# A change to a kernel

A Trainium2 kernel in raw Bass. Each change is traced through the code before it is run; then its result is given, and at the end why.

## The inputs

From the reference program:

~~~python
kernel_name = 'mk_decoder_postln_d1_seqx_r4_f02ba1'
~~~

The reference program's inputs, by name, type and shape:

~~~text
x: float32 [16, 256, 256]
ctx_1024: float32 [16, 256, 256]
itok_BxSx2_0_63: int32 [16, 256, 2]
L0_attn_qkv_weight: float32 [768, 256]
L0_attn_proj_weight: float32 [256, 256]
L0_attn_proj_bias: float32 [256]
L0_xattn_Wq: float32 [256, 256]
L0_xattn_Wk: float32 [256, 256]
L0_xattn_Wv: float32 [256, 256]
L0_xattn_Wo: float32 [256, 256]
L0_xattn_bo: float32 [256]
L0_ffn_U1: float32 [256, 64]
L0_ffn_V1: float32 [64, 1024]
L0_ffn_b1: float32 [1024]
L0_ffn_U2: float32 [1024, 64]
L0_ffn_V2: float32 [64, 256]
L0_ffn_b2: float32 [256]
~~~

## The kernel

This version passes the check below. Parts that the changes do not touch are left out, as marked.

~~~python
from contextlib import ExitStack
import numpy as np
import concourse.bass as bass
from concourse import mybir
F32 = mybir.dt.float32
F32R = mybir.dt.float32r
F16 = mybir.dt.float16
I32 = mybir.dt.int32
U32 = mybir.dt.uint32
ALU = mybir.AluOpType
ACT = mybir.ActivationFunctionType
AX = mybir.AxisListType
P = 128
B, T, C = 16, 256, 256
TT = T // P
CC = C // P
# ... lines 17 to 22 left out
NB = 3
# ... lines 24 to 44 left out
def wait(eng, sem, value):
    if not isinstance(value, int) or value > 0:
        eng.wait_ge(sem, value)
def build(nc, a):
    ctx = ExitStack()
    with ctx:
# ... lines 51 to 79 left out
        cos_t, sin_t = (tables[:, i * B * T // 2:(i + 1) * B * T // 2].bitcast(F16) for i in range(2))
# ... lines 81 to 103 left out
        y1 = sb("y1", [P, TT, C])
# ... lines 105 to 107 left out
        mr1 = sb("mr1", [P, TT])
        nm1 = sb("nm1", [P, TT])
        nm2 = sb("nm2", [P, TT])
        rs1 = sb("rs1", [P, TT])
        x1_tm = sb("x1_tm", [P, TT, C])
        x1b = sb("x1b", [P, NB, TT, C])
        x1_fm = parts("x1_fm", [P, CC, T])
        k16 = sb("k16", [P, CC, T], F16)
        q16 = sb("q16", [P, CC, T], F16)
        rot, k_rot = sb("rot", [P, CC, T], F16), sb("k_rot", [P, CC, T], F16)
        q_cos, k_cos = sb("q_cos", [P, CC, T], F16), sb("k_cos", [P, CC, T], F16)
        q_sin, k_sin = sb("q_sin", [P, CC, T], F16), sb("k_sin", [P, CC, T], F16)
# ... lines 120 to 151 left out
        FR = [pb(f"FR{i}", [P, 512]) for i in range(2)]
        BK = [pb(f"BK{i}", [P, 512]) for i in range(2)]
# ... lines 154 to 164 left out
        s_k_placed = [[sem(f"s_k_placed{i}_{e}") for e in range(2)] for i in range(NB)]
        s_k_const = sem("s_k_const")
        s_q_placed = [sem(f"s_q_placed{i}") for i in range(NB)]
# ... lines 168 to 174 left out
        s_x_hi, s_xs, s_c_hi, s_cs = map(sem, ("s_x_hi", "s_xs", "s_c_hi", "s_cs"))
# ... lines 176 to 181 left out
        s_q1_mm, s_kv1_mm, s_k2_mm, s_v2_mm, s_vk_mm, s_lin_mm = map(
            sem, ("s_q1_mm", "s_kv1_mm", "s_k2_mm", "s_v2_mm", "s_vk_mm", "s_lin_mm"))
# ... lines 184 to 187 left out
        s_q1_ev, s_kv1_ev, s_k2_ev, s_v2_ev, s_vk_ev, s_lin_ev = map(
            sem, ("s_q1_ev", "s_kv1_ev", "s_k2_ev", "s_v2_ev", "s_vk_ev", "s_lin_ev"))
        s_lint_ev, s_proj_ev, s_x1t_ev, s_q2_ev = map(sem, ("s_lint_ev", "s_proj_ev", "s_x1t_ev", "s_q2_ev"))
# ... lines 191 to 195 left out
        s_q_part, s_k_part = sem("s_q_part"), sem("s_k_part")
# ... lines 197 to 205 left out
        s_mr1 = sem("s_mr1")
        s_xb, s_x1, s_x1b, s_x2, s_x2b, s_y = map(sem, ("s_xb", "s_x1", "s_x1b", "s_x2", "s_x2b", "s_y"))
        s_apart = sem("s_apart")
        def wait_apart(eng, sem, value):
            wait(eng, sem, value)
            eng.sem_inc(s_apart, 1)
        N_W_REST = 5
        N_K_DMA, N_Q_DMA = 4, 2
        def on(i):
            return 0 <= i < B
        LAST = B - 1
# ... lines 217 to 227 left out
        N_DVE_LO = 6
        SA, SB = SC
# ... lines 230 to 235 stand in the diff
                wait(sp, s_xs, m - 1)
                sp.dma_start(x_fm[:, m % 2], a["x_fm"][m]).then_inc(s_x_fm[m % 2], 16)
            def load_x_tm(m):
                wait(sp, s_proj_ev, m - 1)
                sp.dma_start(x_tm[:, m % 2], a["x_tm"][m]).then_inc(s_x_tm[m % 2], 16)
            def load_c(m):
                wait(sp, s_cs, m - 1)
                sp.dma_start(c_fm[:, m % 2], a["c_fm"][m]).then_inc(s_c_fm[m % 2], 16)
            def place_k(n):
                sp.wait_ge(s_k_rope, n + 1)
                wait(sp, s_s2_mm, NQ * (n - 2))
                for e in range(2):
                    for s in range(2):
                        for f in range(2):
                            src, dst = PR * (e + 2 * s) + D2 * f, TR * s + D2 * f
                            sp.dma_start(
                                k_blk[n % NB][dst:dst + D2].rearrange("p (c e) f t -> p c e f t", e=2)[:, :, e, f],
                                k_rope[src:src + D2]).then_inc(s_k_placed[n % NB][e], 16)
            def place_q(n):
                sp.wait_ge(s_q_rope, n + 1)
                grp = q_grp[n % NB][:].rearrange("p (c e) t -> p e c t", e=2)
                for s in range(2):
                    src, dst = TR * s + PR, TR * s
                    sp.dma_start(grp[dst:dst + PR, 1], grp[src:src + PR, 0]).then_inc(s_q_placed[n % NB], 16)
            def stage_in(k, dst, name):
                sp.dma_start(dst, a[name]).then_inc(s_stage[k], 16)
            for c in range(2):
                sp.dma_start(pos[64 * c:64 * c + 64], a["pos"][c].unsqueeze(0).broadcast_to([4, B, T])
# ... lines 264 to 276 left out
            sp.wait_ge(s_k_zeros, NB)
# ... lines 278 to 292 left out
            def tables_in(lo, hi, done):
                for i, dst in enumerate((cos_t, sin_t)):
                    sp.dma_start(dst[:, lo:hi], a["rope"][i].rearrange("c h f n -> (c h f) n")[:, lo:hi].unsqueeze(0)
                                 .broadcast_to([8, D2, hi - lo])).then_inc(done, 16)
# ... lines 297 to 302 left out
            sp.dma_start(b_o2[:], a["b_o2"].unsqueeze(0).broadcast_to([P, C])).then_inc(s_b_o2, 16)
# ... lines 304 to 311 left out
            place_q(0)
# ... lines 313 to 318 left out
            sp.dma_start(b_ff2[:], a["b_ff2"].unsqueeze(0).broadcast_to([P, C])).then_inc(s_b_ff2, 16)
            tables_of_pair(0)
            load_x_tm(3)
            place_q(1)
            for b in range(B):
                if on(b + 4):
                    load_x_fm(b + 4)
                if on(b + 3):
# ... lines 327 to 336 stand in the diff
                    load_x_tm(b + 4)
            def fetch(i, h):
# ... lines 339 to 349 left out
            sp.wait_ge(s_proj_ev, B)
# ... lines 351 to 355 left out
            for h in range(2):
                sp.wait_ge(s_x2_out[h], 16 * (B // 2))
# ... lines 358 to 363 left out
        def _(pool):
            def split_in(m, src, dst, loaded, used, s_hi, s_lo):
                pool.wait_ge(loaded[m % 2], 16 * (m // 2 + 1))
                for done, count in used:
                    wait(pool, done, count)
                hi, lo, x = flat(dst[0][:]), flat(dst[1][:]), flat(src[:, m % 2])
                pool.tensor_scalar(hi, x, 1.0, 0.0, ALU.mult, ALU.add).then_inc(s_hi, 1)
                pool.wait_ge(s_hi, m + 1)
                pool.tensor_tensor(lo, x, hi.bitcast(F32), ALU.subtract).then_inc(s_lo, 1)
            def split_x(m):
                split_in(m, x_fm, xs_fm, s_x_fm, ((s_kv1_mm, 2 * m), (s_q1_mm, m)), s_x_hi, s_xs)
            def split_c(m):
                split_in(m, c_fm, cs_fm, s_c_fm, ((s_v2_mm, m), (s_k2_mm, m)), s_c_hi, s_cs)
            def residual_bias(m):
                pool.wait_ge(s_x_tm[m % 2], 16 * (m // 2 + 1))
                if m == 0:
# ... lines 380 to 406 stand in the diff
                                   ALU.add).then_inc(s_q_rope, 1)
            def att_scale(p):
                pool.wait_ge(s_rden2, p + 1)
                out = flat(lin_tm[:]).rearrange("p (q b u d) -> p q b u d", q=2, b=T // HP, u=2)
                for half in range(2):
                    part = slice(2 * half, 2 * half + 2)
                    pool.tensor_tensor(out[:, :, :, half], o_tok[:, part, :, 0:D2],
                                       rden2[:, part].unsqueeze(3).broadcast_to([P, 2, T // HP, D2]), ALU.mult
                                       ).then_inc(s_att_ev, 1)
            def att_lo(p):
                pool.wait_ge(s_att_hi, p + 1)
                pool.wait_ge(s_att_raw, p + 1)
                pool.tensor_tensor(flat(att_fm[1][:]), flat(att_raw[:]), flat(att_fm[0][:]).bitcast(F32), ALU.subtract
                                   ).then_inc(s_attt_ev, 1)
            def rstd1(n):
                if n == 0:
                    pool.wait_ge(s_half, 1)
                pool.wait_ge(s_ve1, 2 * n + 2)
                pool.tensor_tensor(rs1[:], ve1[:], minus_half[:], ALU.pow).then_inc(s_rs1, 1)
                pool.wait_ge(s_rs1, n + 1)
                pool.tensor_tensor(mr1[:], nm1[:], rs1[:], ALU.mult).then_inc(s_mr1, 1)
            def residual2(n):
                pool.wait_ge(s_x1, 2 * n + 2)
                if n == 0:
                    pool.wait_ge(s_b_o2, 16)
                wait(pool, s_wo_ev, n - 2)
                pool.tensor_tensor(x1b[:, n % NB], x1_tm[:], b_o2[:].unsqueeze(1).broadcast_to([P, TT, C]),
                                   ALU.add).then_inc(s_x1b, 1)
            def norm2(q):
# ... lines 436 to 438 left out
                wait(pool, s_x2t_mm, q)
                for t in range(TT):
                    pool.tensor_scalar(x2_tm[:, t], y2[:, t], nm2[:, t:t + 1], rs2[:, t:t + 1],
                                       ALU.add, ALU.mult).then_inc(s_x2, 1)
            def keep_x2(q):
# ... lines 444 to 446 left out
                wait(pool, s_x2_out[q % 2], 16 * (q // 2))
                pool.tensor_tensor(x2b[:, q % 2], x2_tm[:],
# ... lines 449 to 474 stand in the diff
            pool.memset(kv1_tm[:], 1.0).then_inc(s_ones, 1)
            for i in range(NB):
                pool.memset(k_blk[i][:].bitcast(F32), 0.0).then_inc(s_k_zeros, 1)
            for i in range(NB):
                pool.memset(v_aug[i][:], 1.0).then_inc(s_v_ones, 1)
            split_x(0)
# ... lines 481 to 486 left out
            split_x(1)
            residual_bias(0)
            split_c(1)
            weights_lo(Q2, s_qo_lo)
            rstd1(0)
            split_x(2)
# ... lines 493 to 498 stand in the diff
            weights_lo(O2, s_qo_lo)
            split_x(3)
            residual2(1)
            weights_lo(V1, s_ff_lo)
            weights_lo(DD2, s_ff_lo)
            residual_bias(2)
# ... lines 505 to 507 left out
            att_scale(LAST - 1)
            att_lo(LAST - 1)
            keep_x2(LAST - 2)
            att_scale(LAST)
            norm2(LAST - 1)
            att_lo(LAST)
# ... lines 514 to 516 left out
            def norm3(i):
                for h in range(2):
# ... lines 519 to 523 left out
                    for t in range(TT):
                        pool.tensor_scalar(y_out[:, h, t], y3[:, h, t], nm3[:, h, t:t + 1], rs3[:, h, t:t + 1],
                                           ALU.add, ALU.mult).then_inc(s_y, 1)
# ... lines 527 to 530 left out
        def _(act):
# ... lines 532 to 536 left out
            act.dma_start(b_p1[:], a["b_p1"].unsqueeze(0).broadcast_to([P, C])).then_inc(s_b_p1, 16)
# ... lines 538 to 546 left out
            act.activation(tab[:, 2], red[:, 0], ACT.Sin, scale=-1.0).then_inc(s_tab, 1)
            act.wait_ge(s_ones, 1)
            def ev_q1(m):
                act.wait_ge(s_q1_mm, m + 1)
                act.activation(q1_fm[:].rearrange("p c t -> p (c t)"), BK[0][:], ACT.Relu).then_inc(s_q1_ev, 1)
            def ev_kv1(m, t, src):
                act.wait_ge(s_kv1_mm, 2 * m + t + 1)
                act.activation(kv1_tm[:, t, :, 0:P], src[:].rearrange("p (c e) -> p c e", e=P),
                               ACT.Relu).then_inc(s_kv1_ev, 1)
            def ev_v2(n, src=BK[0]):
                if n == 0:
                    act.wait_ge(s_v_ones, NB)
                act.wait_ge(s_v2_mm, n + 1)
                act.activation(v_aug[n % NB][:, :, :, 0:D2],
                               src[:].rearrange("p (t h d) -> p t h d", t=TT, h=H2),
                               ACT.Copy).then_inc(s_v2_ev, 1)
            def ev_k2(n, src=FR[0]):
                act.wait_ge(s_k2_mm, n + 1)
                wait(act, s_k_rope, n)
                act.activation(flat(k16[:]), src[:], ACT.Copy).then_inc(s_k2_ev, 1)
            def ev_q2(n, src=FR[0]):
                act.wait_ge(s_q2_mm, n + 1)
                wait(act, s_q_rope, n)
                act.activation(flat(q16[:]), src[:], ACT.Copy).then_inc(s_q2_ev, 1)
            def ev_shift(b):
                act.wait_ge(s_shift_mm, b + 1)
                act.activation(q_grp[b % NB][TR + PR:P], shift_t16[TR + PR:P].unsqueeze(1).broadcast_to([PR, HC, T]),
                               ACT.Copy).then_inc(s_shift_ev, 1)
# ... lines 575 to 586 stand in the diff
                act.activation(flat(att_fm[0][:]), flat(att_raw[:]), ACT.Copy).then_inc(s_att_hi, 1)
            def ev_x1(n, src=FR[0]):
                act.wait_ge(s_x1t_mm, n + 1)
                act.activation(flat(x1_fm[0][:]), src[:], ACT.Copy).then_inc(s_x1_hi, 1)
            def ev_x2t(q):
                act.wait_ge(s_x2t_mm, q + 1)
                act.activation(x2_fm[:].rearrange("p c t -> p (c t)"), FR[1][:], ACT.Copy).then_inc(s_x2t_ev, 1)
            def ev_p(q):
                act.wait_ge(s_p_mm, q + 1)
                wait(act, s_p_ev, q)
                act.activation(p_hi[R:P], FR[1][R:P, 0:T], ACT.Copy).then_inc(s_p_hi, 1)
                act.activation(p_fm[0:R, q * T:(q + 1) * T], FR[1][0:R, 0:T], ACT.Copy).then_inc(s_p_hi, 1)
            def exp_chunk(b, j):
                if b == 0 and j == 0:
                    act.wait_ge(s_tab_out, 16 * 8)
                    act.wait_ge(s_w_lo, N_DVE_LO)
                    act.wait_ge(s_qo_lo, 2)
                    act.wait_ge(s_ff_lo, 2)
                act.wait_ge(s_s2_mm, NQ * b + j + 1)
                wait(act, s_pv_mm, NQ * b + j - 3)
                act.activation(probs[:, j % 4], (SC[j % 2] if b == LAST else SB)[:], ACT.Exp, scale=SCALE).then_inc(s_exp, 1)
            def step(b):
# ... lines 609 to 653 stand in the diff
            weights_hi(P1)
            ev_k2(0, SA0)
            ev_v2(0, SA1)
            weights_hi(Q2)
            ev_kv1(1, 0, SB0)
# ... lines 659 to 665 stand in the diff
            ev_q2(0, SB1)
            weights_hi(O2)
            ev_lint(1)
            act.preload_act_table(ACT.Exp)
            ev_kv1(2, 0, BK[1])
# ... lines 671 to 677 stand in the diff
            ev_lint(2, FR[1])
            def last_step():
                exp_chunk(LAST - 1, 7)
                ev_shift(LAST)
                exp_chunk(LAST, 0)
                exp_chunk(LAST, 1)
                ev_x2t(LAST - 2)
                exp_chunk(LAST, 2)
                exp_chunk(LAST, 3)
                ev_p(LAST - 2)
                exp_chunk(LAST, 4)
                ev_att(LAST - 1)
                exp_chunk(LAST, 5)
                exp_chunk(LAST, 6)
                exp_chunk(LAST, 7)
# ... lines 693 to 697 left out
            def gelu(i, f):
# ... lines 699 to 701 left out
                act.activation(gel[:, f], SC[f % 4 // 2][:].rearrange("p h t -> p (h t)")[
                    :, FB * (f % 2):FB * (f % 2) + FB], ACT.Gelu_apprx_tanh,
                    bias=b_ff1[:, f:f + 1]).then_inc(s_gelu, 1)
# ... lines 705 to 707 left out
            act.wait_ge(s_pv_mm, NQ * B - 2)
            for f in range(4):
                gelu(0, f)
            act.wait_ge(s_pv_mm, NQ * B)
# ... lines 712 to 732 left out
        def _(dve):
# ... lines 734 to 739 left out
            dve.tensor_scalar(ang[:], ang[:], freq[:, 0:1], None, ALU.mult).then_inc(s_ang, 1)
            dve.wait_ge(s_ang, 2)
            for k, quarter in enumerate((0.0, 0.25)):
                ins = dve.tensor_scalar(turns[:, k], ang[:], 1.0 / TWO_PI, quarter, ALU.mult, ALU.add)
# ... lines 744 to 747 left out
            dve.scalar_tensor_tensor(red[:], turns[:], -PI_A, ang[:].unsqueeze(1).broadcast_to([P, 2, T]),
                                     ALU.mult, ALU.add).then_inc(s_ang, 1)
            dve.wait_ge(s_ang, 5)
            dve.scalar_tensor_tensor(red[:], turns[:], -PI_B, red[:], ALU.mult, ALU.add).then_inc(s_ang, 1)
# ... lines 752 to 757 left out
            dve.scalar_tensor_tensor(red[:], turns[:], -PI_C, red[:], ALU.mult, ALU.add).then_inc(s_ang, 1)
# ... lines 759 to 768 left out
            def vk(n, src=FR[1]):
                dve.wait_ge(s_vk_mm, n + 1)
                dve.tensor_tensor(vk_sb[:], src[:, 0:CC * VW].rearrange("p (c e) -> p c e", c=CC),
# ... lines 772 to 779 stand in the diff
                dve.wait_ge(s_lin_den, 3 * n + 3)
                for t in range(TT):
                    for c in range(CC):
                        ins = dve.tensor_tensor(
                            lin_tm[:, t, c * P:(c + 1) * P].rearrange("p (h e) -> p h e", h=G1),
                            den[t][:, c, 0:P].rearrange("p (h e) -> p h e", h=G1),
                            rden1[:, t, c].unsqueeze(2).broadcast_to([P, G1, D1]), ALU.mult)
                    ins.then_inc(s_lin_ev, 1)
# ... lines 788 to 790 left out
            def k_halves(n):
                dve.wait_ge(s_k2_ev, n + 1)
                turn_halves(k_rot, k16, s_k_rot)
            def rope_k_first():
                cos, sin = (t[:, 0:T].unsqueeze(1).broadcast_to([P, CC, T]) for t in (cos_t, sin_t))
                dve.wait_ge(s_tab_first, 32)
                dve.tensor_tensor(k_cos[:], k16[:], cos, ALU.mult).then_inc(s_k_part, 1)
                dve.wait_ge(s_k_rot, 1)
                dve.tensor_tensor(k_sin[:], k_rot[:], sin, ALU.mult).then_inc(s_k_part, 1)
                dve.wait_ge(s_k_part, 2)
                dve.tensor_tensor(k_rope[:], k_cos[:], k_sin[:], ALU.add).then_inc(s_k_rope, 1)
            def q_halves(n):
                dve.wait_ge(s_q2_ev, n + 1)
                turn_halves(rot, q16, s_q_rot)
            def rope_q(n):
                q_halves(n)
                if n == 0:
                    dve.wait_ge(s_q_zeros, NB)
                cos, sin = (t[:, n * T:(n + 1) * T].unsqueeze(1).broadcast_to([P, CC, T]) for t in (cos_t, sin_t))
                dve.tensor_tensor(q_cos[:], q16[:], cos, ALU.mult).then_inc(s_q_part, 1)
                dve.wait_ge(s_q_rot, n + 1)
                dve.tensor_tensor(q_sin[:], rot[:], sin, ALU.mult).then_inc(s_q_part, 1)
            def rope_q_sum(n):
                wait(dve, s_s2_mm, NQ * (n - 2))
                dve.wait_ge(s_q_part, 2 * n + 2)
# ... lines 816 to 821 left out
            def add1(n, src=FR[1]):
                dve.wait_ge(s_proj_mm, n + 1)
                dve.wait_ge(s_xb, n + 1)
                wait(dve, s_x1, 2 * n)
                dve.tensor_tensor(y1[:], src[:].rearrange("p (t c) -> p t c", t=TT), x_tm[:, n % 2], ALU.add
                                  ).then_inc(s_proj_ev, 1)
# ... lines 828 to 835 left out
            def stats1(n):
                stats(y1, (s_proj_ev, n + 1), st1, s_st1, mv1, s_mv1, 2 * n)
                dve.tensor_scalar(ve1[:], mv1[:, :, 1], LN_EPS, None, ALU.add).then_inc(s_ve1, 1)
                dve.tensor_scalar(nm1[:], mv1[:, :, 0], -1.0, None, ALU.mult).then_inc(s_ve1, 1)
# ... lines 840 to 843 left out
            def ev_p(p):
                dve.wait_ge(s_p_hi, 2 * p + 2)
                dve.tensor_tensor(p_fm[R:P, p * T:(p + 1) * T], FR[1][R:P, 0:T], p_hi[R:P].bitcast(F32),
                                  ALU.subtract).then_inc(s_p_ev, 1)
            def row_max(b, c, src=SA):
                t, q = c % TT, S1_GROUPS[c // TT]
                dve.wait_ge(s_s1_mm, NQ * b + c + 1)
                dve.tensor_reduce(nmax[:, t, :, 2 * q:2 * q + 2], src[:].rearrange("p (s f) t -> p s f t", s=2),
                                  AX.X, ALU.max, negate=True).then_inc(s_max, 1)
            def shift(b):
                dve.wait_ge(s_max, NQ * b + NQ)
                dve.tensor_scalar(nmax_c[:], nmax[:], MAX_CLAMP, -MAX_CLAMP, ALU.min, ALU.max).then_inc(s_shift_part, 1)
                dve.wait_ge(s_shift_part, 2 * b + 1)
                src = nmax_c[:].rearrange("p t u h -> p (t u) h")
                out = shift16[:].rearrange("p t (u z h) -> p (t u) z h", u=2, z=NQ)
                dve.tensor_scalar(out[:, :, 6], src, 1.0 / MAX_UNIT, None, ALU.mult).then_inc(s_shift_part, 1)
                dve.wait_ge(s_shift_part, 2 * b + 2)
                dve.scalar_tensor_tensor(out[:, :, 7], out[:, :, 6], -MAX_UNIT, src,
                                         ALU.mult, ALU.add).then_inc(s_shift, 1)
            def ev_shift(b):
                dve.wait_ge(s_shift_mm, b + 1)
                dve.tensor_copy(q_grp[b % NB][PR:2 * PR], shift_t16[PR:2 * PR].unsqueeze(1).broadcast_to([PR, HC, T])
                                ).then_inc(s_shift_ev, 1)
            def turn_pv(b, half):
                dve.wait_ge(s_pv_mm, NQ * b + NQ // 2 * (half + 1))
                dve.transpose(o_tok[:, 2 * half:2 * half + 2].rearrange("p q b r -> p (q b r)"), BK[half][:]
                              ).then_inc((s_pvc_ev, s_pvd_ev)[half], 1)
# ... lines 871 to 874 left out
            def att_turn(p):
                dve.wait_ge(s_att_ev, 2 * p + 2)
                wait(dve, s_attt_ev, p)
                dve.transpose(flat(att_raw[:]), flat(lin_tm[:])).then_inc(s_att_raw, 1)
            def raise_p(i):
                if i == 0:
                    dve.wait_ge(s_q_rope, B)
                    dve.wait_ge(s_k_rope, B)
                dve.wait_ge(s_p_ev, 2 * i + 2)
                dve.tensor_copy(p_up[R:P, i * FB:(i + 1) * FB], p_fm[0:R, i * FB:(i + 1) * FB]).then_inc(s_p_up, 1)
            def add2(p, src=BK[1]):
                dve.wait_ge(s_wo_mm, p + 1)
                dve.wait_ge(s_x1b, p + 1)
                wait(dve, s_x2, 2 * p)
                dve.tensor_tensor(y2[:], src[:].rearrange("p (t c) -> p t c", t=TT), x1b[:, p % NB], ALU.add
                                  ).then_inc(s_wo_ev, 1)
            def stats2(p):
                stats(y2, (s_wo_ev, p + 1), st2, s_st2, mv2, s_mv2, 2 * p)
                dve.tensor_scalar(ve2[:], mv2[:, :, 1], LN_EPS, None, ALU.add).then_inc(s_ve2, 1)
# ... lines 894 to 948 stand in the diff
            k_halves(0)
            lint(0, SA0)
            add1(0, SA1)
            stats1(0)
            rope_k_first()
            vk(1, BK[1])
            k_halves(1)
            ev_x1(0, SB0)
            lin(1)
            rope_q(0)
            rope_q_sum(0)
            lint(1)
            row_max(0, 0)
            add1(1, FR[0])
            row_max(0, 1, SB)
            stats1(1)
            row_max(0, 2)
            vk(2, BK[1])
            row_max(0, 3, SB)
            lin(2, (BK[1], BK[0]))
            ev_x1(1, FR[1])
            row_max(0, 4)
            rope_q(1)
            rope_q_sum(1)
            row_max(0, 5, SB)
            lint(2, FR[1])
            row_max(0, 6)
            row_max(0, 7, SB)
            shift(0)
            for b in range(LAST):
                step(b)
            ev_shift(LAST)
# ... lines 981 to 1001 left out
            def ffn_block(i):
# ... lines 1003 to 1012 left out
                for h in range(2):
                    stats(y3[:, h], (s_y3, 2 * i + h + 1), st3[:, h], s_st3, mv3[:, h], s_mv3, 4 * i + 2 * h)
                    dve.tensor_scalar(ve3[:, h], mv3[:, h, :, 1], LN_EPS, None, ALU.add).then_inc(s_ve3, 1)
                    dve.tensor_scalar(nm3[:, h], mv3[:, h, :, 0], -1.0, None, ALU.mult).then_inc(s_ve3, 1)
            ffn_block(0)
            ev_p(LAST)
# ... lines 1019 to 1022 left out
        def _(pe):
# ... lines 1024 to 1028 left out
            def feature_major(out, w, col, x):
                for o in range(CC):
                    mm = product(out[:, o * T:(o + 1) * T],
                                 lambda i, c: w[i][:, c, col + o * P:col + (o + 1) * P], lambda i, c: x[i][:, c])
                return mm
            def q1(m):
                if m >= 3:
                    pe.wait_ge(s_v2_ev, m - 1)
                feature_major(BK[0], w_q1, 0, xs_fm).then_inc(s_q1_mm, 1)
            def kv1(m, t, out):
                if t == 0:
                    pe.wait_ge(s_xs, m + 1)
                    if m >= 3:
                        pe.wait_ge(s_proj_ev, m)
                product(out[:], lambda i, c: xs_fm[i][:, c, t * P:(t + 1) * P],
                        lambda i, c: w_kv1[i][:, c]).then_inc(s_kv1_mm, 1)
            def kv1_first():
                pe.wait_ge(s_xs, 1)
# ... lines 1047 to 1053 left out
            def project(dst, src, w, t):
                return product(dst[:, t * C:(t + 1) * C], lambda i, c: src[i][:, c, t * P:(t + 1) * P],
                               lambda i, c: w[i][:, c])
# ... lines 1057 to 1063 stand in the diff
                    pe.wait_ge(s_pvc_ev, n - 1)
                for t in range(TT):
                    mm = project(out, cs_fm, w_v2, t)
                mm.then_inc(s_v2_mm, 1)
            def vk(m, out=FR[1]):
                pe.wait_ge(s_kv1_ev, 2 * m + 2)
                for c in range(CC):
                    for t in range(TT):
                        mm = pe.matmul(out[:, c * VW:(c + 1) * VW], kv1_tm[:, t, c, 0:P], kv1_tm[:, t, CC + c],
# ... lines 1073 to 1085 stand in the diff
                mm.then_inc(s_lin_mm, 1)
            def turn(dst, src, done):
# ... lines 1088 to 1095 left out
            def proj1(m, out=FR[1]):
                pe.wait_ge(s_lint_ev, m + 1)
                for t in range(TT):
                    mm = project(out, lin_fm, w_p1, t)
# ... lines 1100 to 1107 stand in the diff
                feature_major(out, w_q2, 0, x1_fm).then_inc(s_q2_mm, 1)
            def scores1(n, c):
                t, q = c % TT, S1_GROUPS[c // TT]
                out = SC[c % 2] if n == 0 else SA
                if n == 0 and c == 0:
                    pe.wait_ge(s_k_const, 16 * 2 * NB)
                if c == 0:
                    pe.wait_ge(s_k_placed[n % NB][0], 16 * N_K_DMA * (n // NB + 1))
                    pe.wait_ge(s_q_rope, n + 1)
                if c == HC:
                    pe.wait_ge(s_k_placed[n % NB][1], 16 * N_K_DMA * (n // NB + 1))
                    pe.wait_ge(s_q_placed[n % NB], 16 * N_Q_DMA * (n // NB + 1))
                wait(pe, s_max, NQ * n + c if n > 0 else c - 1)
                for s in range(2):
                    rows = slice(TR * s, TR * s + SR)
                    mm = pe.matmul(out[:, 2 * s:2 * s + 2].rearrange("p h t -> p (h t)"),
                                   q_grp[n % NB][rows, q, t * P:(t + 1) * P],
                                   k_blk[n % NB][rows, q].rearrange("p f t -> p (f t)"), start=True, stop=True)
                mm.then_inc(s_s1_mm, 1)
            def shift_t(b):
                if b == 0:
                    pe.wait_ge(s_w_rest, 16 * N_W_REST)
                    pe.wait_ge(s_q2_ev, 2)
                pe.wait_ge(s_shift, b + 1)
                if on(b + 2):
                    pe.wait_ge(s_lint_ev, b + 3)
                else:
                    pe.wait_ge(s_q2_ev, B)
                for t in range(TT):
                    mm = pe.transpose(shift_t16[:, t * P:(t + 1) * P], shift16[:, t], ident16[:])
                mm.then_inc(s_shift_mm, 1)
            def scores2(b, j):
                q, t = j // 2, j % 2
                out = SC[j % 2] if b == LAST else SB
                if j == 0:
                    pe.wait_ge(s_shift_ev, 2 * b + 2)
                if b < LAST:
                    wait(pe, s_exp, NQ * b + j)
                elif j > 0:
                    pe.wait_ge(s_exp, NQ * b + j - 1)
                for f in range(2):
                    for s in range(2):
                        rows = slice(TR * s, TR * (s + 1))
                        mm = pe.matmul(out[:, 2 * s + f], k_blk[b % NB][rows, q, f, t * P:(t + 1) * P],
                                       q_grp[b % NB][rows, q], start=True, stop=True)
                mm.then_inc(s_s2_mm, 1)
            def pv(b, j):
                q, t = j // 2, j % 2
                pe.wait_ge(s_exp, NQ * b + j + 1)
                if j == 0:
                    pe.wait_ge(s_v2_ev, min(b + 2, B))
                    if on(b + 3):
                        pe.wait_ge(s_q1_ev, b + 4)
                    if b == LAST:
                        pe.wait_ge(s_pvc_ev, b)
                if j == 4 and b < LAST:
                    wait(pe, s_wo_ev, b)
                elif j == 4:
                    pe.wait_ge(s_pvd_ev, b)
                for k in range(HC):
                    mm = pe.matmul(BK[q // 2][HP * k:HP * (k + 1), (q % 2) * T:(q % 2 + 1) * T],
                                   v_aug[b % NB][:, t, HC * q + k], probs[:, j % 4, k],
                                   start=(t == 0), stop=(t == TT - 1))
                mm.then_inc(s_pv_mm, 1)
            def wo(p, out=BK[1]):
# ... lines 1173 to 1175 left out
                for t in range(TT):
                    mm = project(out, att_fm, w_o2, t)
# ... lines 1178 to 1187 stand in the diff
            def p_ff(q):
                pe.wait_ge(s_x2t_ev, q + 1)
                for c in range(CC):
                    mm = pe.matmul(FR[1][:, 0:T], w_u1[:, c], x2_fm[:, c], start=(c == 0), stop=(c == CC - 1))
# ... lines 1192 to 1266 stand in the diff
            for _ in range(6):
                pe.matmul(BK[1][:], kv1_tm[:, 0, 0, 0:P], kv1_tm[:].rearrange("p t c e -> p (t c e)")[:, 0:512],
# ... lines 1269 to 1273 left out
            k2(0, SA0)
            vk(0, out=BK[1])
            pe.wait_ge(s_w_lo, V2 + 1)
            v2(0, SA1)
            lin(0, 0, FR[0])
            lin(0, 1, FR[1])
            kv1(1, 0, SB0)
            pe.wait_ge(s_early_const, 32)
            pe.wait_ge(s_k2_ev, 1)
            lin_t(0, SA0)
            kv1(1, 1, SB1)
# ... lines 1285 to 1288 left out
            vk(1, out=BK[1])
            k2(1, SA0)
            lin(1, 0, FR[0])
            lin(1, 1, FR[1])
            x1_t(0, SB0)
            v2(1)
            pe.wait_ge(s_qo_lo, 1)
            q2(0, SB1)
# ... lines 1297 to 1299 left out
            pe.wait_ge(s_k2_ev, 2)
            pe.wait_ge(s_proj_ev, 1)
            scores1(0, 0)
            proj1(1, FR[0])
            pe.wait_ge(s_q2_ev, 1)
# ... lines 1305 to 1368 left out
            def v2_ff(i):
                pe.wait_ge(s_qf_ev, i + 1)
                for h in range(2):
                    if not isinstance(i, int) or i > 0:
                        pe.wait_ge(s_y3, 2 * i + h - 1)
                    else:
                        pe.wait_ge((s_pvc_ev, s_wo_ev)[h], B)
# ... lines 1376 to 1389 left out
            pe.wait_ge(s_exp, NQ * B - 1)
# ... lines 1391 to 1464 left out
~~~

## The check

Each version is built for the chip and then run in the instruction-level simulator with its race detector on. The run must end, and the outputs must be finite and agree with the reference within bounds. A version can fail by a data race, a semaphore race, a deadlock, NaN or inf, wrong values, a read of memory that it has not written, or a refusal by the build. The simulator fills memory that was never written with NaN and refuses most reads of bytes that still belong to an earlier tile.

## Change 1, to the kernel above

~~~diff
--- before.py
+++ after.py
@@ -230,6 +230,8 @@
         SA0, SA1, SB0, SB1 = (s[:, 2 * i:2 * i + 2].rearrange("p h t -> p (h t)") for s in SC for i in range(2))
         shift_t16 = FR[0][:].bitcast(F16)[:, 0:T]
         block = ctx.enter_context(nc.Block())
+        def table(t, n):
+            return t[:, n * T:(n + 1) * T].unsqueeze(1).broadcast_to([P, CC, T])
         @block.sync
         def _(sp):
             def load_x_fm(m):
@@ -327,10 +329,10 @@
                     load_c(b + 3)
                 if on(b + 2):
                     place_k(b + 2)
+                if on(b + 2):
+                    place_q(b + 2)
                 if on(b - 2):
                     keep(b - 2)
-                if on(b + 2):
-                    place_q(b + 2)
                 if b % 2 == 0 and on(b + 4):
                     tables_of_pair(b // 2 + 1)
                 if on(b + 4):
@@ -380,27 +382,26 @@
                     pool.wait_ge(s_b_p1, 16)
                 pool.tensor_tensor(x_tm[:, m % 2], x_tm[:, m % 2], b_p1[:].unsqueeze(1).broadcast_to([P, TT, C]),
                                    ALU.add).then_inc(s_xb, 1)
-            def rope_k(n):
-                cos, sin = (t[:, n * T:(n + 1) * T].unsqueeze(1).broadcast_to([P, CC, T]) for t in (cos_t, sin_t))
+            def rope_k_cos(n):
                 if n == 1:
                     pool.wait_ge(s_tab_first, 32)
                 if n >= 2 and n % 2 == 0:
                     pool.wait_ge(s_tab_in[(n // 2 - 1) % 2], 32 * ((n // 2 - 1) // 2 + 1))
                 pool.wait_ge(s_k2_ev, n + 1)
-                pool.tensor_tensor(k_cos[:], k16[:], cos, ALU.mult).then_inc(s_k_part, 1)
+                pool.tensor_tensor(k_cos[:], k16[:], table(cos_t, n), ALU.mult).then_inc(s_k_part, 1)
+            def rope_k(n):
                 pool.wait_ge(s_k_rot, n + 1)
-                pool.tensor_tensor(k_sin[:], k_rot[:], sin, ALU.mult).then_inc(s_k_part, 1)
-                if n >= 1:
-                    for e in range(2):
-                        pool.wait_ge(s_k_placed[(n - 1) % NB][e], 16 * N_K_DMA * ((n - 1) // NB + 1))
+                pool.tensor_tensor(k_sin[:], k_rot[:], table(sin_t, n), ALU.mult).then_inc(s_k_part, 1)
+                for e in range(2):
+                    pool.wait_ge(s_k_placed[(n - 1) % NB][e], 16 * N_K_DMA * ((n - 1) // NB + 1))
                 pool.wait_ge(s_k_part, 2 * n + 2)
                 pool.tensor_tensor(k_rope[:], k_cos[:], k_sin[:], ALU.add).then_inc(s_k_rope, 1)
+            def rope_q_cos(n):
+                pool.wait_ge(s_q2_ev, n + 1)
+                pool.tensor_tensor(q_cos[:], q16[:], table(cos_t, n), ALU.mult).then_inc(s_q_part, 1)
             def rope_q(n):
-                cos, sin = (t[:, n * T:(n + 1) * T].unsqueeze(1).broadcast_to([P, CC, T]) for t in (cos_t, sin_t))
-                pool.wait_ge(s_q2_ev, n + 1)
-                pool.tensor_tensor(q_cos[:], q16[:], cos, ALU.mult).then_inc(s_q_part, 1)
                 pool.wait_ge(s_q_rot, n + 1)
-                pool.tensor_tensor(q_sin[:], rot[:], sin, ALU.mult).then_inc(s_q_part, 1)
+                pool.tensor_tensor(q_sin[:], rot[:], table(sin_t, n), ALU.mult).then_inc(s_q_part, 1)
                 wait(pool, s_s2_mm, NQ * (n - 2))
                 pool.wait_ge(s_q_part, 2 * n + 2)
                 pool.tensor_tensor(q_grp[n % NB][:].rearrange("p (c e) t -> p e c t", e=2)[:, 0], q_cos[:], q_sin[:],
@@ -449,26 +450,29 @@
                                    b_ff2[:].unsqueeze(1).broadcast_to([P, TT, C]), ALU.add).then_inc(s_x2b, 1)
             def step(b):
                 n, m, p, q = b + 2, b + 3, b - 1, b - 2
+                if on(n):
+                    rstd1(n)
                 if on(q):
                     norm2(q)
                 if on(n):
-                    rstd1(n)
+                    rope_k_cos(n)
+                if on(p):
+                    att_scale(p)
+                if on(n):
+                    rope_k(n)
+                    residual2(n)
+                if on(p):
+                    att_lo(p)
+                if on(n):
+                    rope_q_cos(n)
+                if on(m):
+                    residual_bias(m)
                 if on(m + 1):
                     split_x(m + 1)
-                if on(p):
-                    att_scale(p)
-                if on(n):
-                    rope_k(n)
-                if on(p):
-                    att_lo(p)
-                if on(m):
-                    residual_bias(m)
+                if on(n):
+                    rope_q(n)
                 if on(q):
                     keep_x2(q)
-                if on(n):
-                    rope_q(n)
-                if on(n):
-                    residual2(n)
                 if on(m):
                     split_c(m)
             pool.memset(minus_half[:], -0.5).then_inc(s_half, 1)
@@ -493,6 +497,7 @@
             residual2(0)
             residual_bias(1)
             pool.wait_ge(s_q_rope, 1)
+            rope_k_cos(1)
             rope_k(1)
             split_c(2)
             rstd1(1)
@@ -575,12 +580,12 @@
             def ev_lint(m, src=FR[0]):
                 act.wait_ge(s_lint_mm, m + 1)
                 act.activation(flat(lin_fm[0][:]), src[:], ACT.Copy).then_inc(s_lin_hi, 1)
-            def norm1(n):
-                act.wait_ge(s_mr1, n + 1)
-                wait(act, s_x1b, n)
-                for t in range(TT):
-                    act.activation(x1_tm[:, t], y1[:, t], ACT.Identity, bias=mr1[:, t:t + 1],
-                                   scale=rs1[:, t:t + 1]).then_inc(s_x1, 1)
+            def norm1(n, t):
+                if t == 0:
+                    act.wait_ge(s_mr1, n + 1)
+                    wait(act, s_x1b, n)
+                act.activation(x1_tm[:, t], y1[:, t], ACT.Identity, bias=mr1[:, t:t + 1],
+                               scale=rs1[:, t:t + 1]).then_inc(s_x1, 1)
             def ev_att(p):
                 act.wait_ge(s_att_raw, p + 1)
                 wait(act, s_wo_mm, p)
@@ -609,45 +614,40 @@
                 n, m, p, q = b + 2, b + 3, b - 1, b - 2
                 if on(p):
                     exp_chunk(p, 7)
-                if on(b):
-                    ev_shift(b)
+                ev_shift(b)
+                exp_chunk(b, 0)
                 if on(m):
                     ev_kv1(m, 0, FR[1])
-                    ev_q1(m)
-                if on(b):
-                    exp_chunk(b, 0)
+                if on(n):
+                    norm1(n, 0)
                 if on(m):
                     ev_kv1(m, 1, FR[0])
-                if on(b):
-                    exp_chunk(b, 1)
-                if on(n):
-                    norm1(n)
-                if on(n):
-                    ev_k2(n)
-                if on(b):
-                    exp_chunk(b, 2)
+                exp_chunk(b, 1)
+                if on(n):
+                    ev_k2(n, FR[1])
+                if on(m):
+                    ev_q1(m)
+                exp_chunk(b, 2)
+                if on(n):
+                    norm1(n, 1)
+                if on(q):
+                    ev_x2t(q)
+                exp_chunk(b, 3)
                 if on(n):
                     ev_x1(n)
-                if on(b):
-                    exp_chunk(b, 3)
+                if on(q):
+                    ev_p(q)
                 if on(p):
                     ev_att(p)
-                if on(q):
-                    ev_x2t(q)
+                exp_chunk(b, 4)
                 if on(n):
                     ev_q2(n)
-                if on(q):
-                    ev_p(q)
-                if on(b):
-                    exp_chunk(b, 4)
-                if on(b):
-                    exp_chunk(b, 5)
-                if on(n):
-                    ev_v2(n)
+                exp_chunk(b, 5)
                 if on(m):
                     ev_lint(m)
-                if on(b):
-                    exp_chunk(b, 6)
+                if on(n):
+                    ev_v2(n)
+                exp_chunk(b, 6)
             ev_kv1(0, 0, FR[1])
             ev_kv1(0, 1, FR[0])
             ev_q1(0)
@@ -659,7 +659,8 @@
             ev_lint(0, SA0)
             ev_kv1(1, 1, SB1)
             ev_q1(1)
-            norm1(0)
+            norm1(0, 0)
+            norm1(0, 1)
             ev_k2(1, SA0)
             ev_x1(0, SB0)
             ev_v2(1)
@@ -671,7 +672,8 @@
             ev_kv1(2, 1, FR[1])
             weights_hi(V1)
             ev_q1(2)
-            norm1(1)
+            norm1(1, 0)
+            norm1(1, 1)
             weights_hi(DD2)
             ev_x1(1, FR[1])
             ev_q2(1)
@@ -772,8 +774,8 @@
                                   vk_mask[:].unsqueeze(1).broadcast_to([P, CC, VW]), ALU.mult).then_inc(s_vk_ev, 1)
             def lin(n, src=FR):
                 den = [src[t][:, 0:CC * VW].rearrange("p (c e) -> p c e", c=CC) for t in range(TT)]
+                dve.wait_ge(s_lin_mm, 2 * n + TT)
                 for t in range(TT):
-                    dve.wait_ge(s_lin_mm, 2 * n + t + 1)
                     dve.tensor_scalar(den1[:, t], den[t][:, :, P:VW], DEN_EPS, None, ALU.add).then_inc(s_lin_den, 1)
                 dve.wait_ge(s_lin_den, 3 * n + 2)
                 dve.reciprocal(rden1[:], den1[:]).then_inc(s_lin_den, 1)
@@ -894,55 +896,44 @@
                 dve.tensor_scalar(nm2[:], mv2[:, :, 0], -1.0, None, ALU.mult).then_inc(s_ve2, 1)
             def step(b):
                 n1, n, m, p, q = b + 1, b + 2, b + 3, b - 1, b - 2
+                row_max(n1, 0)
+                ev_shift(b)
                 if on(n):
                     add1(n)
-                if on(b):
-                    ev_shift(b)
-                if on(n1):
-                    row_max(n1, 0)
+                    stats1(n)
+                row_max(n1, 1)
                 if on(q):
                     stats2(q)
-                if on(n1):
-                    row_max(n1, 1)
-                if on(n):
-                    stats1(n)
+                row_max(n1, 2)
                 if on(p):
                     turn_pv(p, 1)
-                if on(n1):
-                    row_max(n1, 2)
+                row_max(n1, 3)
                 if on(p):
                     att_norm(p)
-                if on(n1):
-                    row_max(n1, 3)
                 if on(n):
                     k_halves(n)
+                if on(m):
+                    vk(m, FR[0])
                 if on(p):
                     att_turn(p)
+                row_max(n1, 4)
                 if on(n):
                     ev_x1(n)
-                if on(m):
-                    vk(m)
-                if on(n1):
-                    row_max(n1, 4)
-                if on(n):
-                    q_halves(n)
                 if on(q):
                     ev_p(q)
+                row_max(n1, 5)
+                turn_pv(b, 0)
+                row_max(n1, 6)
+                if on(m):
+                    lin(m)
                 if on(p):
                     add2(p)
-                if on(n1):
-                    row_max(n1, 5)
-                if on(b):
-                    turn_pv(b, 0)
-                if on(m):
-                    lin(m)
-                if on(n1):
-                    row_max(n1, 6)
+                if on(n):
+                    q_halves(n)
                 if on(m):
                     lint(m)
-                if on(n1):
-                    row_max(n1, 7)
-                    shift(n1)
+                row_max(n1, 7)
+                shift(n1)
             vk(0, BK[1])
             weights_lo(P1)
             lin(0)
@@ -1057,7 +1048,9 @@
             def k2(n, out=FR[0]):
                 pe.wait_ge(s_cs, n + 1)
                 if on(n + 1) and n >= 2:
-                    pe.wait_ge(s_kv1_ev, 2 * (n + 1) + 2)
+                    pe.wait_ge(s_kv1_ev, 2 * (n + 1) + 1)
+                elif n >= 2:
+                    pe.wait_ge(s_proj_ev, B)
                 feature_major(out, w_k2, 0, cs_fm).then_inc(s_k2_mm, 1)
             def v2(n, out=BK[0]):
                 if n >= 2:
@@ -1073,13 +1066,14 @@
                                        start=(t == 0), stop=(t == TT - 1))
                 mm.then_inc(s_vk_mm, 1)
             def lin(m, t, out):
-                if t == 0:
-                    pe.wait_ge(s_q1_ev, m + 1)
-                    pe.wait_ge(s_vk_ev, m + 1)
-                    if m >= 3:
-                        pe.wait_ge(s_q2_ev, m)
+                pe.wait_ge(s_q1_ev, m + 1)
+                pe.wait_ge(s_vk_ev, m + 1)
+                if t == 0 and m >= 3:
+                    pe.wait_ge(s_q2_ev, m)
                 elif m >= 5:
                     pe.wait_ge(s_p_ev, m - 4)
+                elif m >= 3:
+                    pe.wait_ge(s_k2_ev, m)
                 for c in range(CC):
                     mm = pe.matmul(out[:, c * VW:(c + 1) * VW], q1_fm[:, c, t * P:(t + 1) * P], vk_sb[:, c],
                                    start=True, stop=True)
@@ -1100,8 +1094,8 @@
                 mm.then_inc(s_proj_mm, 1)
             def x1_t(n, out=FR[0]):
                 pe.wait_ge(s_x1, 2 * n + 2)
-                if n >= 2:
-                    pe.wait_ge(s_k2_ev, n + 1)
+                if on(n + 1) and n >= 2:
+                    pe.wait_ge(s_vk_ev, n + 2)
                 turn(out, x1_tm, s_x1t_mm)
             def q2(n, out=FR[0]):
                 pe.wait_ge(s_x1t_ev, n + 1)
@@ -1178,10 +1172,8 @@
                 mm.then_inc(s_wo_mm, 1)
             def x2_t(q):
                 pe.wait_ge(s_x2, 2 * q + 2)
-                if on(q + 5):
-                    pe.wait_ge(s_vk_ev, q + 6)
-                elif q + 5 == B:
-                    pe.wait_ge(s_proj_ev, B)
+                if on(q + 4):
+                    pe.wait_ge(s_k2_ev, q + 5)
                 else:
                     pe.wait_ge(s_p_ev, q)
                 turn(FR[1], x2_tm, s_x2t_mm)
@@ -1192,75 +1184,59 @@
                 mm.then_inc(s_p_mm, 1)
             def step(b):
                 n1, n, m, p, q = b + 1, b + 2, b + 3, b - 1, b - 2
-                if on(n1):
-                    scores1(n1, 0)
+                scores1(n1, 0)
                 if on(p):
                     scores2(p, 7)
-                if on(b):
-                    shift_t(b)
+                shift_t(b)
                 if on(m):
-                    kv1(m, 0, FR[1])
                     q1(m)
-                if on(n1):
-                    scores1(n1, 1)
-                if on(b):
-                    scores2(b, 0)
                 if on(p):
                     pv(p, 6)
                     pv(p, 7)
+                scores2(b, 0)
+                scores1(n1, 1)
                 if on(m):
+                    kv1(m, 0, FR[1])
                     kv1(m, 1, FR[0])
-                if on(n1):
-                    scores1(n1, 2)
-                if on(b):
-                    scores2(b, 1)
-                if on(n):
-                    k2(n)
-                if on(n1):
-                    scores1(n1, 3)
-                if on(b):
-                    scores2(b, 2)
-                    pv(b, 0)
-                    pv(b, 1)
-                if on(n):
-                    x1_t(n)
+                scores1(n1, 2)
+                scores2(b, 1)
+                if on(n):
+                    k2(n, FR[1])
+                scores1(n1, 3)
+                scores2(b, 2)
                 if on(m):
-                    vk(m)
-                if on(n1):
-                    scores1(n1, 4)
-                if on(b):
-                    scores2(b, 3)
+                    vk(m, FR[0])
                 if on(q):
                     x2_t(q)
-                if on(n):
-                    q2(n)
+                pv(b, 0)
+                pv(b, 1)
+                scores2(b, 3)
+                scores1(n1, 4)
+                if on(n):
+                    x1_t(n)
                 if on(q):
                     p_ff(q)
+                pv(b, 2)
+                pv(b, 3)
+                scores1(n1, 5)
+                scores2(b, 4)
+                if on(n):
+                    q2(n)
+                scores2(b, 5)
+                scores1(n1, 6)
+                if on(m):
+                    lin(m, 1, FR[1])
+                    lin(m, 0, FR[0])
                 if on(p):
                     wo(p)
-                if on(n1):
-                    scores1(n1, 5)
-                if on(b):
-                    scores2(b, 4)
-                    pv(b, 2)
-                    pv(b, 3)
-                if on(m):
-                    lin(m, 0, FR[0])
-                    lin(m, 1, FR[1])
-                if on(n1):
-                    scores1(n1, 6)
-                if on(b):
-                    scores2(b, 5)
                 if on(n):
                     v2(n)
                 if on(m):
                     lin_t(m)
-                if on(n1):
-                    scores1(n1, 7)
-                if on(b):
-                    scores2(b, 6)
-                    pv(b, 4)
-                    pv(b, 5)
+                scores2(b, 6)
+                scores1(n1, 7)
+                pv(b, 4)
+                pv(b, 5)
                 if on(m):
                     proj1(m)
             pe.wait_ge(s_ones, 1)
~~~

### Trace

**Step 1. Hunks in diff order.**
- `table(t, n)`: slice helper for `cos_t`/`sin_t`.
- SP: `place_q(b + 2)` moves before `keep(b - 2)`.
- Pool: `rope_k`/`rope_q` are split into cos parts and the rest (`k_cos`, `q_cos`, `s_k_part`, `s_q_part`); `step` is reordered; the prologue adds `rope_k_cos(1)`.
- ACT: `norm1(n, t)` is one half per call; `step` is reordered; `ev_k2` reads FR[1].
- DVE: `lin` waits `2 * n + TT` first; `step` is reordered; `vk` reads FR[0].
- PE: `k2` writes FR[1]; `lin`, `x1_t` and `x2_t` get new waits; `step` is reordered, with `q1(m)` before `kv1(m, 0)`, `vk` into FR[0], and `lin` t=1 before t=0.

**Step 2. Rope split.** `table` returns the same slice as the removed tuples. Does the sin half lose its table wait? `rope_k_cos(n)` holds it earlier on the same Pool queue, and `rope_q_cos(n)` follows `rope_k_cos(n)` in each step. `k_cos` at n=1 was read by DVE's `rope_k_first`; `wait(act, s_k_rope, n)` in `ev_k2(1)` makes `s_k2_ev` 2 follow that read. `s_k_part` at n=1 reaches 4 = 2*1+2. The removed `if n >= 1` guard matters only for n=0, which Pool never runs.

**Step 3. `norm1` halves.** For n=2, t=0 waits `s_mr1` 3 and `s_x1b` 2; t=1 follows on ACT. `s_x1` reaches 6 after both. `add1(3)` waits `s_x1` 6, so `y1`, and through `stats1` also `rs1` and `mr1`, are not rewritten early. `x1_t` and `residual2` wait `2 * n + 2`, both halves.

**Step 4. FR[1], middle trip b=5 (n=7, m=8, q=3).**
- `kv1(8,0)` waits `s_proj_ev` 8: `add1(7)` has read it.
- `k2(7)` waits `s_kv1_ev` 17 = 2*8+1: `ev_kv1(8,0)`.
- `x2_t(3)` waits `s_k2_ev` 8: `ev_k2(7)`.
- `p_ff(3)` waits `s_x2t_ev` 4.
- `lin(8,1)` waits `s_p_ev` 4, which covers both ACT reads through `s_p_hi` 8.
- `proj1(8)` follows `s_lint_ev` 9, after DVE `lin(8)`.

At b=0, `lin(3,1)` waits `s_k2_ev` 3. At b=13, `k2(15)` waits `s_proj_ev` 16. At b=14, `x2_t(12)` waits `s_p_ev` 12. Every handover of this bank has its reader's count.

**Step 5. FR[0], same trip.** `shift_t(5)` waits `s_lint_ev` 8. `kv1(8,1)` comes after `scores2(5,0)`, which waits `s_shift_ev` 12, both evacuations. `vk(8)` waits `s_kv1_ev` 18. `x1_t(7)` waits `s_vk_ev` 9. `q2(7)` waits `s_x1t_ev` 8. `lin(8,0)` waits `s_q2_ev` 8. At b=13 `x1_t(15)` has no vk wait, but there is no `kv1` or `vk` there, and the shift was evacuated before `scores2(13,0)`.

**Step 6. BK[0] and BK[1].** `q1(8)` waits `s_v2_ev` 7; `pv(5,0)` waits `s_q1_ev` 9; `v2(7)` waits `s_pvc_ev` 6, `turn_pv(5,0)`. `pv(5,4)` waits `s_wo_ev` 5, `add2(4)`. At b=0, DVE's `lin(2, (BK[1], BK[0]))` has read BK[0] before `q1(3)`, because `shift_t(0)` waits `s_lint_ev` 3 and `lint(2)` follows `lin(2)` on DVE.

**Step 7. Deadlock?** The long chain: `pv(b,0)` needs `ev_q1(m)`, which sits behind `exp_chunk(b,1)` and `ev_k2(n)`; their producers `scores2(b,1)` and `k2(n)` precede `pv(b,0)` on PE. `exp_chunk(b,3)` sits behind `ev_x2t(q)`; `x2_t(q)` precedes `scores2(b,3)`. `exp_chunk(b,4)` sits behind `ev_att(p)`, fed by `att_turn` before `row_max(n1,4)`, itself fed by `att_scale` on Pool. `lin` t=1 before t=0 meets DVE's wait for both. SP's `place_q` waits `rope_q(b+2)`; nothing before that on Pool needs the same trip's `keep`. No cycle appears in the printed waits.

**Step 8. What did `q1` stand behind before?** The old order was `kv1(m, 0, FR[1])`, then `q1(m)`. `q1` reads `xs_fm`, whose ready count is `s_xs`; the only printed waits on it in this path are in `kv1`: `pe.wait_ge(s_xs, m + 1)`. `q1` holds only `pe.wait_ge(s_v2_ev, m - 1)`. The new order puts `q1(m)` after `shift_t(b)` and before `kv1(m, 0)`. So what orders `split_x(m)` before `q1(m)`?

For b≥1: `scores1(n1, 0)` waits `s_q_rope` b+2, raised by Pool `rope_q(b+1)` in Pool step b-1. That step runs `split_x(b+3)` = `split_x(m)` earlier. The Trainium skill's GPSIMD page says each core runs its instructions in FIFO order and an instruction completes when all eight cores are done, so the later completion implies the earlier one. Check b=1: `rope_q(2)` follows `split_x(4)`. Covered.

**Step 9. First trip, b=0, m=3.** `scores1(1, 0)` waits `s_q_rope` 2, but this count comes from DVE's prologue `rope_q_sum(1)`, not from Pool. `s_k_placed[1][0]` 64 rests on `s_k_rope` 2, Pool `rope_k(1)`, which precedes `split_x(3)`. `s_max` 8 is DVE `row_max(0,7)`.

`shift_t(0)` waits `s_w_rest` (DMA), `s_q2_ev` 2, `s_shift` 1 and `s_lint_ev` 3. `s_q2_ev` 2 follows `norm1(1)`, which needs `s_mr1` 2 from Pool `rstd1(1)`, again before `split_x(3)`. DVE up to `shift(0)` needs `s_xb` 2, from `residual_bias(1)`, earlier still.

Pool work after `split_x(3)` is `residual2(1)` (`s_x1b` 2), V1 and DD2 (`s_ff_lo`) and `residual_bias(2)` (`s_xb` 3). Their printed waiters are `norm1(2)`, `exp_chunk(0,0)` and `add1(2)`; all three come later than anything `q1(3)` waits for: `exp_chunk(0,0)` follows `scores2(0,0)`, issued after `q1(3)`, and `add1(2)` is in DVE step 0 after `ev_shift(0)`.

Hence no printed wait puts the write `pool.tensor_tensor(lo, x, hi.bitcast(F32), ...)` of `split_x(3)` before the reads of `q1(3)`. PE prologue lines 1305 to 1368 and the weight staging waits are left out; a wait there could order them, but `kv1(2)` would need only `s_xs` 3.

**Step 10. Weighing.** Bank handovers, semaphore counts and the wait graph hold. The one open pair is Pool's write and PE's read of `xs_fm` for m=3, on the first trip. If Pool happens to finish early, values are right, yet the pair stays unordered for a detector. The forecast is a data race at `q1(3)`; a hidden ordering in the prologue is the remaining chance of a pass.

Verdict before the run: it fails with a data race (chance of passing: 34 in 100).

### Result

The version failed with a data race.

~~~text
RaceCondition: Single-core race (core 0)
READ(xs_fm_h) without proper synchronization with prior op WRITE(xs_fm_h) which is Pool instruction #38, but this READ is only synchronized with Pool instructions through #36.
Prior Instruction I-571 :  PL TensorScalarPtr wait:S[s_q1_mm]>=3 out=[dt.float32r@xs_fm_h_set:[[512, 128], [1, 512]]] in=[dt.float32@x_fm_set+512:[[1024, 128], [1, 512]], 1, 0] op0=AluOpType.mult reverse0=False op1=AluOpType.add reverse1=False apply_transpose=False is_tensor_scalar_addr=False is_scalar_tensor_tensor=False is_tensor_tensor_scan=False negate_second_output=False  update:S[s_x_hi]++1
Current Instruction I-4310 :  PE Matmult wait:S[s_v2_ev]>=2 out=[dt.float32@BK0_set:[[512, 128], [1, 256]]] in=[dt.float32r@xs_fm_h_set:[[512, 128], [1, 256]], dt.float32r@w_q1_h_set:[[512, 128], [1, 128]]] start_tensor_calc=True stop_tensor_calc=False tile_size=(128, 128) tile_position=(0, 0) 
~~~

## Trying a fix

Steps 8 to 10 found this. The READ I-4310 is `q1(3)` (`s_v2_ev` >= 2), the WRITE I-571 the hi half of `split_x(3)` (`s_q1_mm` >= 3), Pool #38; PE is ordered only through #36. `q1` needs its own `s_xs` wait.

~~~diff
--- before.py
+++ after.py
@@ -1026,4 +1026,5 @@
                 if m >= 3:
                     pe.wait_ge(s_v2_ev, m - 1)
+                    pe.wait_ge(s_xs, m + 1)
                 feature_major(BK[0], w_q1, 0, xs_fm).then_inc(s_q1_mm, 1)
             def kv1(m, t, out):
~~~

`s_xs` 4 follows both halves of `split_x(3)`, since the lo write waits for the hi one. `split_x(3)` needs only `q1` and `kv1` of earlier sequences, and `split_x(m)` for later m stands in Pool's previous trip, so no cycle is added. The prologue calls are unchanged. What remains is a second race in the reordered steps, hidden by this early stop; the printed bank and buffer handovers show none. Chance of passing: 85 in 100.

The patched version deadlocked.

~~~text
DeadlockException: Deadlock detected!
simulate(): machine quiescent with 43 timeline(s) still parked — deadlock:
  core 0 I-1531: parked on SemWait { wait: SyncWait { sync_type: semaphore, id: 172, ant_name: Some("s_lint_mm"), wait_mode: sem_ge_imm, wait_value: Some(5), wait_reg: None }, receive_overhead_ns: 8 }
  core 0 I-1533: parked on DeviceAcquire { device: Engine { engine: Activation, component: WAIT_STAGE }, role: OTHER, parts: DeviceParts { mask: 65535, mode: 0 } }
  core 0 I-1535: parked on DeviceAcquire { device: Engine { engine: Activation, component: WAIT_STAGE }, role: OTHER, parts: DeviceParts { mask: 65535, mode: 0 } }
  core 0 I-168: parked on SemWait { wait: SyncWait { sync_type: semaphore, id: 214, ant_name: Some("s_q_rope"), wait_mode: sem_ge_imm, wait_value: Some(4), wait_reg: None }, receive_overhead_ns: 0 }
[cut]
~~~

### A second try, on top of the first

The first fault is gone; the run reaches trip b=1 and shows a cycle that it hid. ACT waits `s_lint_mm` 5 in `ev_lint(4)`; `s_q_rope` 4 is likely SP's `place_q(3)`. The change moved `residual2(n)` before `att_lo(p)` in Pool's `step`. With n=3, `residual2(3)` waits `s_wo_ev` 1, from `add2(0)`, since `x1b` slot 3 % 3 = 0 is still to be read. `add2(0)` needs `wo(0)`, which reads `att_fm[1]`, written by `att_lo(0)` behind `residual2(3)` on Pool. PE thus stops at `wo(0)` (its own wait is left out), before `lin_t(4)`, and Pool never reaches `rope_q(3)`. The `s_wo_ev` wait guards a live slot and must stay; `residual2(n)` has to follow `att_lo(p)`. After `rope_q(n)` it holds back neither rope nor splits.

~~~diff
--- before.py
+++ after.py
@@ -461,5 +461,4 @@
                 if on(n):
                     rope_k(n)
-                    residual2(n)
                 if on(p):
                     att_lo(p)
@@ -472,4 +471,5 @@
                 if on(n):
                     rope_q(n)
+                    residual2(n)
                 if on(q):
                     keep_x2(q)
~~~

`att_lo(p)` now precedes the wait for `add2(p)`, so `wo(p)` can run. `rope_q(n)` waits for `q_halves(n)`, behind `add2(p)` on DVE, and neither needs `residual2(n)`. Its first waiter `norm1(n + 1, 0)` stands in ACT's next trip, so `x1_tm` stays guarded and no cycle is added. The risk is another race or cycle in later trips or the tail, which no run has reached yet. Chance of passing: 84 in 100.

The patched version passed the check.

The pass confirms both repairs: `q1` waits for its operand, and `residual2(n)` no longer holds back `att_lo(p)`. That PE stood at `wo(0)` rests on a left-out wait. "holds back neither rope nor splits" needs a limit: `keep_x2(q)` and `split_c(m)` stand behind `residual2(n)`. Its waits do not hold them back, because `rope_q(n)` already follows `norm1(n, 1)` and `add2(p)` through `s_q_rot`. "needs only `q1` and `kv1`" omits the `s_x_fm` load. The patch cures both faults; a simulator pass settles nothing about the chip.

## Why change 1 failed

In the passing kernel, PE ran `kv1(m, 0, FR[1])` just before `q1(m)`, and its `pe.wait_ge(s_xs, m + 1)` covered both. Pool #36 is likely the `mr1` product of `rstd1(1)`, reached through `s_mr1`, `norm1(1)` and `s_q2_ev` 2.

The deciding rule comes from the Trainium skill's overview: engines run in parallel and synchronize only through semaphores. A chip could therefore multiply stale or half-written `xs_fm`, depending on timing.

The second fault turns on queue order: a wait on an in-order engine also holds back everything queued behind it. A wait whose producer needs such later work can never be met. In the passing kernel `residual2(n)` stood after `att_lo(p)`, so its wait for `add2(b - 1)` held back no operand of `wo(b - 1)`. At b = 0 the wait value is 0 and `wait` emits nothing, so the cycle first closes at b = 1.

The trace in hindsight. Steps 8 and 9 decided it, and the message confirms m = 3 and settles the doubt about the hidden prologue lines. Step 9's list of printed waiters is incomplete: `add2(1)` also waits for `s_x1b` 2. It stands in DVE's trip b=2, so the conclusion holds.

Step 7's "No cycle appears in the printed waits" missed `residual2(3)` at b = 1. The link inside `wo` is left out, so its literal words can stand, but step 10's "the wait graph hold" does not: the first patched version deadlocked.

To carry over. When instructions on one engine's queue are reordered, list the waits each moved one inherited from its old predecessor, and test the first trip, where prologue producers replace the loop's. For a block moved earlier, check that none of its waits needs work now queued behind it.
